# A change to a kernel

A Trainium2 kernel in raw Bass. Each change is traced through the code before it is run; then its result is given, and at the end why.

## The inputs

The reference program's inputs, by name, type and shape:

~~~text
L0_attn_x: float32 [2, 512, 512]
L0_attn_Wq: float32 [512, 512]
L0_attn_Wk: float32 [512, 128]
L0_attn_Wv: float32 [512, 128]
L0_attn_Wo: float32 [512, 512]
L0_ffn_w1q: float32 [1376, 128]
L0_ffn_a1: float32 [2, 512]
L0_ffn_b1: float32 [1376, 2]
L0_ffn_w3q: float32 [1376, 128]
L0_ffn_a3: float32 [2, 512]
L0_ffn_b3: float32 [1376, 2]
L0_ffn_w2q: float32 [512, 344]
L0_ffn_a2: float32 [2, 1376]
L0_ffn_b2: float32 [512, 2]
L1_attn_wq: float32 [512, 4096]
L1_attn_wk: float32 [512, 1024]
L1_attn_wv: float32 [512, 1024]
L1_attn_wo: float32 [4096, 512]
L1_ffn_w_gate_up: float32 [2752, 512]
L1_ffn_w_down: float32 [512, 1376]
~~~

## The kernel

This version passes the check below. Parts that the changes do not touch are left out, as marked.

~~~python
from contextlib import ExitStack
import concourse.bass as bass
from concourse import mybir
F32 = mybir.dt.float32
F32R = mybir.dt.float32r
BF16 = mybir.dt.bfloat16
ALU = mybir.AluOpType
ACT = mybir.ActivationFunctionType
AX_X = mybir.AxisListType.X
P = 128
B, T, D = 2, 512, 512
KT = D // P
NT = B * T // P
QT = T // P
NG, HPG = 8, 4
# ... lines 16 to 25 left out
class LayerNorm:
    RING = 3
    INVERSES = 5
    def __init__(self, nc, m, ctx, name, banks, folded=False, fresh=False, stats=False, first=0, count=NT, ring=RING,
                 row=None, turns=None, wrap=NT, to=None, parted=None):
        sb = lambda n, shape: ctx.enter_context(nc.sbuf_tensor(f"{name}_{n}", shape, F32))
        sem = lambda n: m.once(nc.alloc_semaphore(f"{name}_{n}"))
        self.nc, self.m, self.folded, self.fresh = nc, m, folded, fresh
        self.first, self.count, self.ring, self.wrap = first, count, ring, wrap
        self.parted = parted or [range(first, first + count)]
# ... lines 36 to 57 left out
    def scales(self, dve):
        self.variances(dve)
        self.inverses(dve)
    def variances(self, dve, part=0):
        nc, m = self.nc, self.m
        tiles = self.parted[part]
        if self.stats:
            for t in tiles:
                if self.fresh:
                    dve.wait_ge(m.x_loaded[t], 16)
                last = nc.vector.bn_stats(m.stats[:, t, :], m.x[:, t, :])
            self.link(dve, last)
        for t in tiles:
            last = nc.vector.bn_aggr(self.mv[:, t, :], m.stats[:, t, :])
        self.link(dve, last)
        self.link(dve, nc.vector.tensor_scalar(self.mine(self.ve, part), self.mine(self.mv[:, :, 1], part), EPS, None, ALU.add))
        assert self.steps == self.moments + part * (self.moments + self.INVERSES)
    def inverses(self, dve, part=0):
        nc = self.nc
        ve, sd, y0, y1, y2, rstd = (self.mine(x, part) for x in (self.ve, self.sd, self.y0, self.y1, self.y2, self.rstd))
        dve.wait_ge(self.root, part + 1)
        self.link(dve, nc.vector.reciprocal(y0, sd))
        self.link(dve, nc.vector.tensor_tensor(y1, y0, y0, ALU.mult))
        self.link(dve, nc.vector.tensor_tensor(y2, y1, ve, ALU.mult))
        self.link(dve, nc.vector.tensor_scalar(y1, y2, -0.5, 1.5, ALU.mult, ALU.add))
        self.link(dve, nc.vector.tensor_tensor(rstd, y0, y1, ALU.mult))
    def all_tiles(self):
        return range(self.first, self.first + self.count)
# ... lines 86 to 88 left out
    def parts(self, dve):
        self.scales(dve)
        self.rows(dve, 0)
        self.rows(dve, 1)
        for t in range(self.count):
            if t + 2 < self.count:
                self.rows(dve, t + 2)
            self.low(dve, t)
    def rows(self, dve, t):
        nc, m = self.nc, self.m
        n = self.ring
        if t >= n:
            dve.wait_ge(self.turned, t - n + 1)
        x = self.first + t
        made = nc.vector.tensor_scalar(self.row[:, t % self.ring, :], m.x[:, x, :], self.mv[:, x, 0:1],
                                       self.rstd[:, x:x + 1], ALU.subtract, ALU.mult)
        if self.folded:
            made.then_inc(self.row_made, 1)
            dve.wait_ge(self.row_made, t + 1)
            made = nc.vector.tensor_reduce(self.quarter[:, t % self.ring, :],
                                           self.row[:, t % self.ring, :].rearrange("p (k n) -> p n k", k=KT), AX_X, ALU.add)
        made.then_inc(self.row_ready, 1)
    def low(self, dve, t):
        nc, m = self.nc, self.m
        dve.wait_ge(self.hi_done, t + 1)
        nc.vector.tensor_tensor(self.h_lo[:, :, self.tokens(t)],
                                self.bank[t % len(self.bank)][:, :].rearrange("p (k n) -> p k n", k=KT),
                                self.h_hi[:, :, self.tokens(t)].bitcast(F32), ALU.subtract).then_inc(self.lo_done, 1)
        if self.folded:
            dve.wait_ge(self.f_hi_done, t + 1)
            nc.vector.tensor_tensor(m.f_lo[:, self.tokens(t)], self.fbank[t % self.ring][:, 0:P],
                                    m.f_hi[:, self.tokens(t)].bitcast(F32), ALU.subtract).then_inc(self.lo_done, 1)
# ... lines 121 to 123 left out
    def high(self, act, t):
        nc, m = self.nc, self.m
        act.wait_ge(self.turned, t + 1)
        nc.scalar.activation(self.h_hi[:, :, self.tokens(t)],
                             self.bank[t % len(self.bank)][:, :].rearrange("p (k n) -> p k n", k=KT), ACT.Copy).then_inc(self.hi_done, 1)
        if self.folded:
            nc.scalar.activation(m.f_hi[:, self.tokens(t)], self.fbank[t % self.ring][:, 0:P],
                                 ACT.Copy).then_inc(self.f_hi_done, 1)
    def turn(self, pe, t):
        nc, m = self.nc, self.m
        if t == 0:
            pe.wait_ge(m.fetched, m.fetched_all)
        pe.wait_ge(self.row_ready, t + 1)
        n = self.ring
        if t >= n:
            self.wait(pe, t - n + 1)
        for k in range(KT):
            last = nc.tensor.transpose(self.bank[t % len(self.bank)][:, k * P:(k + 1) * P],
                                       self.row[:, t % self.ring, k * P:(k + 1) * P], m.ident[:, :])
        if self.folded:
            last = nc.tensor.transpose(self.fbank[t % self.ring][:, 0:P], self.quarter[:, t % self.ring, :], m.ident[:, :])
        last.then_inc(self.turned, 1)
# ... lines 146 to 149 left out
AHEAD = 4
# ... lines 151 to 176 left out
def attention1(nc, m, inp, fresh, ahead):
# ... lines 178 to 181 left out
    NC = 6
    V = NC - 1
# ... lines 184 to 187 left out
    LAST = 2 * NG - 1
    with ExitStack() as ctx:
        sb = lambda n, shape, dt=F32: ctx.enter_context(nc.sbuf_tensor(f"a1_{n}", shape, dt))
        ps = lambda n: ctx.enter_context(nc.psum_tensor(f"a1_{n}", [P, 512], F32))
        sem = lambda n: ctx.enter_context(nc.semaphore(f"a1_{n}"))
        next_w = [x.rearrange("p (r n) -> p r n", r=NRAW) for x in m.w_split]
        w_hi, w_lo = (x.rearrange("p (c k n) -> p c k n", c=NC, k=KT) for x in m.w_split)
        wo_hi, wo_lo = sb("wo_hi", [P, HPG, D], F32R), sb("wo_lo", [P, HPG, D], F32R)
        p_hi, p_lo = sb("p_hi", [P, B, NC, T], F32R), sb("p_lo", [P, B, NC, T], F32R)
# ... lines 197 to 206 left out
        done = 0 if fresh else QT
        ln = LayerNorm(nc, m, ctx, "n2", score, fresh=fresh, stats=True, first=done, count=NT - done, row=prob[1])
        next_ln = LayerNorm(nc, m, ctx, "n3a", None, count=QT, ring=2, row=rot_a, turns=[xo[(XO_FIRST + XO_ALL * LAST + k) % 2] for k in LN_LAST])
        tables, stats_made = sem("tables"), sem("stats_made")
# ... lines 211 to 218 left out
        split = 0 if fresh else AHEAD
# ... lines 220 to 227 left out
        def turn_v_bank(u):
            return xo[xo_at(u - 1, TURN_V) % 2] if u else xo[NC % 2]
# ... lines 230 to 237 left out
        def _(sp):
            def load(g, k):
                n = 10 * g + k - NRAW_A
                if n >= 0:
                    if n % 10 < NC:
                        sp.wait_ge(w_ready, NC * (n // 10) + n % 10 + 1)
                    else:
                        sp.wait_ge(wo_ready, HPG * (n // 10) + n % 10 - NC + 1)
                load_attention_piece(sp, m, inp, g, k)
            for g in range(NG):
                for k in range(NC + HPG):
                    if g or k >= NRAW_A or fresh:
                        load(g, k)
                    if g == 0 and k == NRAW_A - 1:
                        sp.dma_start(m.rope1[:, :, :], m.rope1_in).then_inc(tables, 16)
            if ahead:
                sp.wait_ge(w_ready, NC * NG)
# ... lines 255 to 259 left out
        def _(pe):
# ... lines 261 to 264 left out
            def project(u, c):
                g, b = u // 2, u % 2
                bank = x_bank(u, c)
                pe.wait_ge(w_ready, NC * g + c + 1)
# ... lines 269 to 278 left out
                else:
                    pe.wait_ge(added, QT * (u - 1) + c - 3)
                tok = slice(b * T, (b + 1) * T)
                for k in range(KT):
                    last = three(bank[:, :], w_hi[:, c, k, :], w_lo[:, c, k, :], m.h_hi[:, k, tok], m.h_lo[:, k, tok],
                                 k == 0, k == KT - 1)
                last.then_inc(x_made, 1)
            def turn_v(u):
                pe.wait_ge(v_read, u + 1)
                pe.wait_ge(rotated, 5 * (u + 1))
                bank = turn_v_bank(u)
                for t in range(QT):
                    last = nc.tensor.transpose(bank[:, t * P:(t + 1) * P], raw_v[:, t * P:(t + 1) * P], m.ident[:, :])
                last.then_inc(v_turned, 1)
            def scores(u, i, bank):
                b, n, per, e = u % 2, (i + 1) * P, HPG // S_BANKS[i], S_ALL * u + S_CUM[i] + bank
                if i == 0:
                    pe.wait_ge(p_ready, 5 * (u + 1))
                if e >= NS:
                    pe.wait_ge(exped, heads_done(e - NS))
                out, q = score[e % NS], slice(i * P, (i + 1) * P)
                for h in range(per):
                    c = 1 + bank * per + h
                    last = three(out[:, h * n:(h + 1) * n], p_hi[:, b, c, q], p_lo[:, b, c, q], p_hi[:, b, 0, 0:n],
                                 p_lo[:, b, 0, 0:n], h == 0, h == per - 1)
                last.then_inc(scored, 1)
            def turn(u, i, j):
                n = J_ALL * u + J_CUM[i] + j
                if j == 0:
                    pe.wait_ge(normed, 2 * (QT * u + i + 1))
                if n >= 2:
                    pe.wait_ge(ring_read, n - 1)
                for h in range(HPG):
                    last = nc.tensor.transpose(ring[n % 2][:, h * P:(h + 1) * P],
                                               prob[i % 2][:, h, j * P:(j + 1) * P], m.ident[:, :])
                last.then_inc(turned, 1)
            def weigh(u, i, j):
                n, b = J_ALL * u + J_CUM[i] + j, u % 2
                pe.wait_ge(ring_read, n + 1)
                if j == 0:
                    if i == 0:
                        pe.wait_ge(v_ready, u + 1)
                    if QT * u + i >= 1:
                        pe.wait_ge(c_ready, QT * u + i)
                v = slice(j * P, (j + 1) * P)
                last = three(cbank[:, :], p_hi[:, b, V, v], p_lo[:, b, V, v], pt_hi[:, n % NPT, :], pt_lo[:, n % NPT, :],
                             j == 0, j == i)
                last.then_inc(pt_used, 1)
            def out_project(u, i):
                g = u // 2
                pe.wait_ge(c_ready, QT * u + i + 1)
                if i < 2:
                    if u < LAST:
                        pe.wait_ge(rotated, 5 * (u + 1) + i + 3)
                    elif i == 1:
                        pe.wait_ge(added, QT * u + 1)
                elif i == 2:
                    pe.wait_ge(rotated, 5 * (u + 2)) if u < LAST else pe.wait_ge(added, QT * u + 2)
                elif u < LAST:
                    pe.wait_ge(added, QT * u + 3)
                else:
                    next_ln.wait(pe, 3)
                bank = out_bank(u, i)
                for h in range(HPG):
                    if u % 2 == 0 and i == 0:
                        pe.wait_ge(wo_ready, HPG * g + h + 1)
                    last = three(bank[:, :], c_hi[:, i % 2, h * P:(h + 1) * P], c_lo[:, i % 2, h * P:(h + 1) * P],
                                 wo_hi[:, h, :], wo_lo[:, h, :], h == 0, h == HPG - 1)
# ... lines 347 to 360 stand in the diff
                if now:
                    turn(u, 1, 1)
                    scores(u, 3, 1)
                    weigh(u, 0, 0)
# ... lines 365 to 380 stand in the diff
                    scores(u, 3, 3)
                    if tail:
                        pe.wait_ge(added, QT * u)
                        next_ln.turn(pe, 0)
                    weigh(u, 2, 0)
                    weigh(u, 2, 1)
                    out_project(u, 1)
                    if tail:
                        next_ln.wait(pe, 1)
# ... lines 390 to 395 stand in the diff
                if more:
                    project(u + 1, V)
                if now:
                    turn(u, 3, 1)
                    turn(u, 3, 2)
                    out_project(u, 2)
                    turn(u, 3, 3)
                    if tail:
                        next_ln.wait(pe, 2)
                        next_ln.turn(pe, 2)
                        pe.wait_ge(added, QT * u + 3)
                        next_ln.turn(pe, 3)
                if u < 0:
                    ln.wait(pe, ln.count)
                if more:
                    scores(u + 1, 0, 0)
                    scores(u + 1, 1, 0)
                    scores(u + 1, 1, 1)
                if now:
                    weigh(u, 3, 0)
                    weigh(u, 3, 1)
                    weigh(u, 3, 2)
                    weigh(u, 3, 3)
                if more:
                    scores(u + 1, 2, 0)
                    turn_v(u + 1)
                    turn(u + 1, 0, 0)
                    scores(u + 1, 2, 1)
                    scores(u + 1, 2, 2)
                if now:
                    out_project(u, 3)
                if more:
                    turn(u + 1, 1, 0)
                    scores(u + 1, 2, 3)
                if then:
                    project(u + 2, 0)
                if more:
                    scores(u + 1, 3, 0)
        @block.vector
        def _(dve):
            def maxima(u, i, bank):
                per, n, e = HPG // S_BANKS[i], (i + 1) * P, S_ALL * u + S_CUM[i] + bank
                dve.wait_ge(scored, e + 1)
                if bank == 0 and QT * u + i >= 2:
                    dve.wait_ge(exped, 16 * u + 4 * i - 4)
                for h in range(per):
                    at = bank * per + h
                    last = masked_maximum(nc, m, score[e % NS][:, h * n:(h + 1) * n], n, nmax[:, i % 2, at:at + 1])
                last.then_inc(maxed, 1)
            def normalise(u, i, pair):
                dve.wait_ge(exped, 16 * u + 4 * i + 2 * (pair + 1))
                heads = slice(2 * pair, 2 * pair + 2)
                nc.vector.reciprocal(rinv[:, i % 2, heads], rsum[:, i % 2, heads]).then_inc(inverted, 1)
                dve.wait_ge(inverted, 2 * (QT * u + i) + pair + 1)
                for h in (2 * pair, 2 * pair + 1):
                    pr = prob[i % 2][:, h, 0:(i + 1) * P]
                    last = nc.vector.tensor_scalar(pr, pr, rinv[:, i % 2, h:h + 1], None, ALU.mult)
                last.then_inc(normed, 1)
            def low(u, i, j):
                n = J_ALL * u + J_CUM[i] + j
                dve.wait_ge(pt_hi_done, n + 1)
                nc.vector.tensor_tensor(pt_lo[:, n % NPT, :], ring[n % 2][:, :],
                                        pt_hi[:, n % NPT, :].bitcast(F32), ALU.subtract).then_inc(ring_read, 1)
            def head_low(u, i):
                dve.wait_ge(c_hi_done, QT * u + i + 1)
                nc.vector.tensor_tensor(c_lo[:, i % 2, :], cbank[:, :], c_hi[:, i % 2, :].bitcast(F32),
                                        ALU.subtract).then_inc(c_ready, 1)
            def rotate(u, c):
                dve.wait_ge(x_made, NC * u + c + 1)
                n = 5 * u + c
                if n >= 2:
                    dve.wait_ge(p_ready, n - 1)
                r, q = x_bank(u, c), 2 * (c > 0)
                nc.vector.tensor_tensor(rot_a[:, c % 2, :], r[:, :], m.rope1[:, q, :], ALU.mult)
                nc.vector.tensor_tensor(rot_b[0:64, c % 2, :], r[64:128, :], m.rope1[64:128, q + 1, :], ALU.mult)
                nc.vector.tensor_tensor(rot_b[64:128, c % 2, :], r[0:64, :], m.rope1[0:64, q + 1, :],
                                        ALU.mult).then_inc(rotated, 1)
            def v_low(u):
                dve.wait_ge(v_hi_done, u + 1)
                nc.vector.tensor_tensor(p_lo[:, u % 2, V, :], turn_v_bank(u)[:, :], p_hi[:, u % 2, V, :].bitcast(F32),
                                        ALU.subtract).then_inc(v_ready, 1)
            def add_out(u, i):
                n = QT * u + i
                dve.wait_ge(outed, (QT + HPG - 1) * u + (i + 1 if i < QT - 1 else QT + HPG - 1))
                xt = m.x[:, (u % 2) * QT + i, :]
                nc.vector.tensor_tensor(xt, out_bank(u, i)[:, :], xt, ALU.add).then_inc(added, 1)
# ... lines 482 to 491 stand in the diff
                if now:
                    normalise(u, 3, 0)
                    normalise(u, 3, 1)
                    low(u, 2, 2)
                    if tail:
                        dve.wait_ge(stats_made, QT)
                        next_ln.scales(dve)
                        next_ln.rows(dve, 0)
                        next_ln.rows(dve, 1)
                    add_out(u, 1)
                    if tail:
                        next_ln.low(dve, 0)
# ... lines 504 to 509 stand in the diff
                    low(u, 3, 1)
                    low(u, 3, 2)
                    if tail:
                        next_ln.low(dve, 1)
                        next_ln.rows(dve, 3)
                    add_out(u, 2)
                    low(u, 3, 3)
                    if tail:
                        next_ln.low(dve, 2)
                        next_ln.low(dve, 3)
                if more:
                    maxima(u + 1, 0, 0)
                    maxima(u + 1, 1, 0)
                    maxima(u + 1, 1, 1)
                    normalise(u + 1, 0, 0)
                    normalise(u + 1, 0, 1)
                    normalise(u + 1, 1, 0)
                if now:
                    head_low(u, 3)
                if more:
                    maxima(u + 1, 2, 0)
                    normalise(u + 1, 1, 1)
                    low(u + 1, 0, 0)
                    v_low(u + 1)
                    maxima(u + 1, 2, 1)
                if now:
                    add_out(u, 3)
                if more:
                    maxima(u + 1, 2, 2)
                    maxima(u + 1, 2, 3)
                    normalise(u + 1, 2, 0)
                    normalise(u + 1, 2, 1)
                    low(u + 1, 1, 0)
                if then:
                    rotate(u + 2, 0)
                if more:
                    head_low(u + 1, 0)
                    low(u + 1, 1, 1)
                if then:
                    rotate(u + 2, 1)
                if more:
                    low(u + 1, 2, 0)
                    maxima(u + 1, 3, 0)
                    maxima(u + 1, 3, 1)
                if then:
                    rotate(u + 2, 2)
                if more:
                    head_low(u + 1, 1)
                    maxima(u + 1, 3, 2)
                    low(u + 1, 2, 1)
                if then:
                    rotate(u + 2, 3)
                if more:
                    add_out(u + 1, 0)
                    maxima(u + 1, 3, 3)
        @block.scalar
        def _(act):
            def exponentials(u, i, heads):
                per = HPG // S_BANKS[i]
                for h in heads:
                    e = S_ALL * u + S_CUM[i] + h // per
                    act.wait_ge(maxed, e + 1)
                    if h == 0 and QT * u + i >= 2:
                        s = QT * u + i - 2
                        act.wait_ge(turned, J_ALL * (s // QT) + J_CUM[s % QT] + s % QT + 1)
                    if h == 0 and u == 0 and i == 1:
                        act.wait_ge(ln.turned, ln.count)
                    n = (i + 1) * P
                    nc.scalar.activation(prob[i % 2][:, h, 0:n], score[e % NS][:, (h % per) * n:(h % per + 1) * n], ACT.Exp,
                                         bias=nmax[:, i % 2, h:h + 1], scale=-1.0, accum_out=rsum[:, i % 2, h:h + 1],
                                         ).then_inc(exped, 1)
            def high(u, i, j):
                n = J_ALL * u + J_CUM[i] + j
                act.wait_ge(turned, n + 1)
                if n >= NPT:
                    act.wait_ge(pt_used, n - NPT + 1)
                nc.scalar.activation(pt_hi[:, n % NPT, :], ring[n % 2][:, :], ACT.Copy).then_inc(pt_hi_done, 1)
            def head_high(u, i):
                act.wait_ge(pt_used, J_ALL * u + J_CUM[i] + i + 1)
                if QT * u + i >= 2:
                    s = QT * u + i - 2
                    act.wait_ge(outed, (QT + HPG - 1) * (s // QT) + (s % QT + 1 if s % QT < QT - 1 else QT + HPG - 1))
                nc.scalar.activation(c_hi[:, i % 2, :], cbank[:, :], ACT.Copy).then_inc(c_hi_done, 1)
            def read_v(u):
                act.wait_ge(x_made, NC * (u + 1))
                if u >= 1:
                    act.wait_ge(v_turned, u)
                nc.scalar.activation(raw_v[:, :], x_bank(u, V)[:, :], ACT.Copy).then_inc(v_read, 1)
            def part_high(u, c):
                act.wait_ge(summed, 5 * u + c + 1)
                nc.scalar.activation(p_hi[:, u % 2, c, :], rot_a[:, c % 2, :], ACT.Copy).then_inc(p_hi_done, 1)
            def v_high(u):
                act.wait_ge(v_turned, u + 1)
                nc.scalar.activation(p_hi[:, u % 2, V, :], turn_v_bank(u)[:, :], ACT.Copy).then_inc(v_hi_done, 1)
            def weights_high(g, c):
                slot, landed, count = piece(g, c)
                act.wait_ge(landed, count)
                if g >= 1:
                    act.wait_ge(x_made, NC * (2 * g - 1) + c + 1)
                nc.scalar.activation(w_hi[:, c, :, :], m.raw[:, slot, :].rearrange("p (k n) -> p k n", k=KT),
                                     ACT.Copy).then_inc(w_hi_done, 1)
            def next_weights_high(p):
                act.wait_ge(m.loaded[p], 16 * (m.loads_before[p] + 1))
                act.wait_ge(x_made, NC * 2 * NG)
                nc.scalar.activation(feed_forward_piece(next_w[0], 0, p), feed_forward_piece(m.raw, 0, p),
                                     ACT.Copy).then_inc(m.f1_w_hi_done, 1)
            def out_weights_high(g, h):
                slot, landed, count = piece(g, NC + h)
                act.wait_ge(landed, count)
                if g >= 1:
                    act.wait_ge(outed, (QT + HPG - 1) * (2 * g - 1) + QT + h)
                nc.scalar.activation(wo_hi[:, h, :], m.raw[:, slot, :], ACT.Copy).then_inc(wo_hi_done, 1)
            if not done:
# ... lines 623 to 635 stand in the diff
                late, early = u % 2 and 1 <= u < LAST, u % 2 == 0 and u + 2 < 2 * NG
                tail = ahead and not more
                if now:
                    exponentials(u, 2, [0])
                if fresh_out:
                    out_weights_high(g, 0)
                if late:
                    weights_high(g + 1, 3)
                if tail:
                    next_weights_high(0)
                if now:
                    high(u, 1, 0)
                    exponentials(u, 2, [1, 2, 3])
                if late:
                    weights_high(g + 1, 4)
                if tail:
                    next_weights_high(1)
                if fresh_out:
                    out_weights_high(g, 1)
                    out_weights_high(g, 2)
                if now:
                    head_high(u, 0)
                if fresh_out:
                    out_weights_high(g, 3)
                if now:
                    high(u, 1, 1)
                if late:
                    weights_high(g + 1, 5)
                if tail:
                    next_weights_high(2)
                if more:
# ... lines 667 to 680 stand in the diff
                    weights_high(g + 1, 0)
                if now:
                    high(u, 2, 2)
                    exponentials(u, 3, [3])
                if early:
# ... lines 686 to 691 stand in the diff
                        next_ln.high(act, 0)
                    high(u, 3, 0)
                    head_high(u, 2)
                if more:
                    part_high(u + 1, 4)
                if now:
                    high(u, 3, 1)
                    high(u, 3, 2)
                if tail:
                    next_ln.high(act, 1)
                if more:
                    read_v(u + 1)
                if now:
                    high(u, 3, 3)
                if tail:
                    next_ln.high(act, 2)
                    next_ln.high(act, 3)
                if more:
                    exponentials(u + 1, 0, range(HPG))
                    exponentials(u + 1, 1, [0, 1, 2])
                if now:
                    head_high(u, 3)
                if more:
                    exponentials(u + 1, 1, [3])
                    v_high(u + 1)
                if early:
                    weights_high(g + 1, 2)
                if more:
                    high(u + 1, 0, 0)
        @block.gpsimd
        def _(pool):
            def part_sum(u, c):
                pool.wait_ge(rotated, 5 * u + c + 1)
                nc.gpsimd.tensor_tensor(rot_a[:, c % 2, :], rot_a[:, c % 2, :], rot_b[:, c % 2, :],
                                        ALU.add).then_inc(summed, 1)
            def part_low(u, c):
                pool.wait_ge(p_hi_done, 5 * u + c + 1)
                nc.gpsimd.tensor_tensor(p_lo[:, u % 2, c, :], rot_a[:, c % 2, :], p_hi[:, u % 2, c, :].bitcast(F32),
                                        ALU.subtract).then_inc(p_ready, 1)
            def weights_low(g, c):
                pool.wait_ge(w_hi_done, NC * g + c + 1)
                nc.gpsimd.tensor_tensor(w_lo[:, c, :, :], m.raw[:, piece(g, c)[0], :].rearrange("p (k n) -> p k n", k=KT),
                                        w_hi[:, c, :, :].bitcast(F32), ALU.subtract).then_inc(w_ready, 1)
            def out_weights_low(g, h):
                pool.wait_ge(wo_hi_done, HPG * g + h + 1)
                nc.gpsimd.tensor_tensor(wo_lo[:, h, :], m.raw[:, piece(g, NC + h)[0], :],
                                        wo_hi[:, h, :].bitcast(F32), ALU.subtract).then_inc(wo_ready, 1)
            for c in range(split, NC):
                weights_low(0, c)
            for u in range(-1, 2 * NG):
                g, more = u // 2, u + 1 < 2 * NG
                late, early = u % 2 and 1 <= u < LAST, u % 2 == 0 and u + 2 < 2 * NG
                if more:
                    part_sum(u + 1, 0)
                    part_low(u + 1, 0)
                    part_sum(u + 1, 1)
                if late:
                    weights_low(g + 1, 5)
                if ahead and not more:
                    for p in range(3):
                        pool.wait_ge(m.f1_w_hi_done, p + 1)
                        nc.gpsimd.tensor_tensor(feed_forward_piece(next_w[1], 0, p), feed_forward_piece(m.raw, 0, p),
                                                feed_forward_piece(next_w[0], 0, p).bitcast(F32),
                                                ALU.subtract).then_inc(m.f1_w_ready, 1)
                if u % 2 == 0:
                    out_weights_low(g, 2)
                    out_weights_low(g, 3)
                if more:
# ... lines 760 to 765 left out
                if early:
# ... lines 767 to 772 left out
                if early:
# ... lines 774 to 796 left out
def project0(nc, m, inp, fresh):
# ... lines 798 to 804 left out
    with ExitStack() as ctx:
        sb = lambda n, shape, dt=F32: ctx.enter_context(nc.sbuf_tensor(f"p0_{n}", shape, dt))
        ps = lambda n: ctx.enter_context(nc.psum_tensor(f"p0_{n}", [P, 512], F32))
        sem = lambda n: m.once(nc.alloc_semaphore(f"p0_{n}"))
# ... lines 809 to 816 left out
        ln = LayerNorm(nc, m, ctx, "n0", [ps(f"turned{k}") for k in range(LayerNorm.RING)], fresh=fresh, wrap=H0_TILES, to=(m.h0_hi, m.h0_lo),
                       parted=PARTS, row=ln_rows.rearrange("p (r d) -> p r d", d=D))
        loaded, tables = [sem(f"loaded{k}") for k in range(KT)], sem("tables")
# ... lines 820 to 824 left out
        def _(sp):
            def load_x(first, count):
                sp.dma_start(m.x[:, first:first + count, :], m.x_in[:, first:first + count, :]).then_inc(m.x_loaded[first], 16)
# ... lines 828 to 838 left out
            for to, of in ((m.cos0, "c_cos0"), (m.sin0, "c_sin0"), (m.nsin0, "c_nsin0")):
                sp.dma_start(to[:, :, :], inp[of]).then_inc(tables, 16)
# ... lines 841 to 845 left out
        def _(pe):
# ... lines 847 to 854 left out
            ln.turn(pe, 0)
            ln.turn(pe, 1)
# ... lines 857 to 868 left out
            ln.turn(pe, 2)
# ... lines 870 to 873 left out
            ln.turn(pe, 3)
# ... lines 875 to 878 left out
            for t in range(2, NT):
# ... lines 880 to 889 left out
                if t + 2 < NT:
                    ln.turn(pe, t + 2)
        @block.scalar
        def _(act):
            def high(t):
                r = rot_a[t % 2]
                act.wait_ge(summed, 2 * t + 1)
                nc.scalar.activation(m.q2[t][:, :, 0:4:2, :], twice(r[:, 0:QW]), ACT.Copy,
                                     scale=float(HD0) ** -0.5).then_inc(hi_done, 1)
                act.wait_ge(summed, 2 * t + 2)
                nc.scalar.activation(m.k2[t][:, :, 0:2, :], twice(r[:, QW:QW + KW]), ACT.Copy).then_inc(hi_done, 1)
            def weights_high(k):
                act.wait_ge(loaded[k], 16)
                nc.scalar.activation(w_hi[:, k, :], raw_w[k], ACT.Copy).then_inc(w_hi_done, 1)
# ... lines 904 to 907 left out
            weights_high(0)
            ln.high(act, 0)
            weights_high(1)
            ln.high(act, 1)
            weights_high(2)
            weights_high(3)
# ... lines 914 to 931 left out
        def _(dve):
            def low(t):
                dve.wait_ge(hi_done, 2 * t + 1)
                query_low(nc, m, t, rot_a[t % 2]).then_inc(q_ready, 1)
# ... lines 936 to 940 left out
            ln.variances(dve, 0)
            fill(0)
            fill(1)
            ln.inverses(dve, 0)
            ln.rows(dve, 0)
            ln.rows(dve, 1)
# ... lines 947 to 950 left out
            ln.low(dve, 0)
            ln.low(dve, 1)
            ln.variances(dve, 1)
            ln.inverses(dve, 1)
            ln.rows(dve, 2)
            ln.rows(dve, 3)
            fill(6)
            fill(7)
            ln.variances(dve, 2)
            ln.low(dve, 2)
            ln.inverses(dve, 2)
            ln.variances(dve, 3)
            ln.inverses(dve, 3)
            ln.rows(dve, 4)
            dve.wait_ge(tables, 16 * 3)
            for t in range(NT):
# ... lines 967 to 971 left out
                if t >= 2:
                    low(t - 1)
                if t >= 1 and t + 4 < NT:
                    ln.rows(dve, t + 4)
# ... lines 976 to 981 left out
                if t == 0:
                    ln.low(dve, 3)
                if t == 1:
                    low(0)
                if 2 <= t < NT - 2:
                    ln.low(dve, t + 2)
# ... lines 988 to 1019 left out
def attend0(nc, m, inp):
# ... lines 1021 to 1036 left out
    done = m.hand_over()
    with ExitStack() as ctx:
        sb = lambda n, shape, dt=F32: ctx.enter_context(nc.sbuf_tensor(f"a0_{n}", shape, dt))
        ps = lambda n: ctx.enter_context(nc.psum_tensor(f"a0_{n}", [P, 512], F32))
        sem = lambda n: m.once(nc.alloc_semaphore(f"a0_{n}"))
# ... lines 1042 to 1056 left out
        next_ln = LayerNorm(nc, m, ctx, "n1a", None, count=QT, ring=1, turns=[None])
# ... lines 1058 to 1070 left out
        nc.clear_and_free_semaphores(done)
# ... lines 1072 to 1083 left out
        def _(pe):
            count = {"score": 0}
# ... lines 1086 to 1092 left out
            def claim_score():
                count["score"] += 1
                if count["score"] > NS:
                    pe.wait_ge(score_read, count["score"] - NS)
                return score[(count["score"] - 1) % NS]
# ... lines 1098 to 1124 left out
            def scores(u, i, x, bank):
# ... lines 1126 to 1137 left out
                scored_by[QT * u + i] = count["score"]
# ... lines 1139 to 1202 left out
            def turn_rows(t):
# ... lines 1204 to 1208 left out
                turned_at[t] = (out, count["score"])
# ... lines 1210 to 1316 left out
        def _(dve):
            count = {"score": 0}
            def next_score():
                count["score"] += 1
                dve.wait_ge(scored, count["score"])
                return score[(count["score"] - 1) % NS]
# ... lines 1323 to 1378 left out
            def low(t):
                dve.wait_ge(c_hi_done, t + 1)
                nc.vector.tensor_tensor(c_lo[:, t % 2, :, :], qkbank[:, :].rearrange("p (k n) -> p k n", k=KT),
                                        c_hi[:, t % 2, :, :].bitcast(F32), ALU.subtract).then_inc(c_ready, 1)
            def add_tile(t):
                nc.vector.tensor_tensor(m.x[:, t, :], next_score()[:, :], m.x[:, t, :], ALU.add).then_inc(score_read, 1)
                dve.wait_ge(score_read, count["score"])
# ... lines 1386 to 1404 left out
            for u in range(-1, NU + 1):
# ... lines 1406 to 1410 left out
                if u == NU - 1:
                    dve.wait_ge(stats_made, QT)
                    next_ln.variances(dve)
                maxima(u, 2, 0, 0)
                maxima(u, 2, 0, 1)
                if first is not None:
                    low(first)
                maxima(u, 2, 0, 2)
                maxima(u, 2, 0, 3)
                if tail:
                    low(QT)
                take_heads(u - 1, 2)
                if tail:
# ... lines 1424 to 1426 left out
                    low(QT + 1)
                    add_tile(QT + 1)
                    low_row(3)
                    low(QT + 2)
# ... lines 1431 to 1437 left out
                if u == NU - 1:
                    next_ln.inverses(dve)
# ... lines 1440 to 1442 left out
                if first is not None:
                    low(first + 1)
# ... lines 1445 to 1455 left out
                if tail:
                    add_tile(QT + 2)
                    low(QT + 3)
# ... lines 1459 to 1498 left out
            def high(u, i, x, j):
                if not live(u):
                    return
                mm = weight_at(u, i, x, j)
                act.wait_ge(exped, mm + 1)
                if mm >= NP:
                    act.wait_ge(weighed, mm - NP + 1)
                nc.scalar.activation(p_hi[:, mm % NP, :], prob[:, mm % NE, :], ACT.Copy).then_inc(p_hi_done, 1)
# ... lines 1507 to 1656 left out
def feed_forward0(nc, m, inp, ahead):
# ... lines 1658 to 1664 left out
    done = m.hand_over()
    with ExitStack() as ctx:
        sb = lambda n, shape, dt=F32: ctx.enter_context(nc.sbuf_tensor(f"f0_{n}", shape, dt))
        ps = lambda n: ctx.enter_context(nc.psum_tensor(f"f0_{n}", [P, 512], F32))
        sem = lambda n: m.once(nc.alloc_semaphore(f"f0_{n}"))
# ... lines 1670 to 1682 left out
        ln = LayerNorm(nc, m, ctx, "n1", out, first=QT, count=QT, ring=2)
        next_ln = LayerNorm(nc, m, ctx, "n2a", [gbank[1]], count=QT, ring=1, row=ln.row)
# ... lines 1685 to 1698 left out
        nc.clear_and_free_semaphores(done)
# ... lines 1700 to 1717 left out
        def _(act):
            def weights_high(n):
                act.wait_ge(w_loaded[n], 16)
                nc.scalar.activation(gate_up_part(w_hi, n), gate_up_raw(m, n), ACT.Copy).then_inc(m.w_hi_done, 1)
# ... lines 1722 to 1747 left out
            for b in range(B):
                for n in range(NM):
# ... lines 1750 to 1755 left out
                    if b == 0 and n == 2:
                        weights_high(2)
                        weights_high(3)
                    if b == 0 and n == 3:
                        weights_high(4)
                        weights_high(5)
# ... lines 1762 to 1838 left out
        def _(dve):
# ... lines 1840 to 1882 left out
            ln.variances(dve)
# ... lines 1884 to 1886 left out
            for b in range(B):
                for n in range(NM):
# ... lines 1889 to 1891 left out
                    if b == 0 and 1 <= n <= QT:
                        ln.low(dve, n - 1)
                    if b == 0 and n == 0:
                        ln.inverses(dve)
                    if b == 0 and n < QT:
                        ln.rows(dve, n)
# ... lines 1898 to 1905 left out
                    if ahead and b and n == FIRST - 2:
                        dve.wait_ge(stats_made, QT)
                        next_ln.variances(dve)
                    if ahead and b and n == FIRST - 1:
                        next_ln.inverses(dve)
                    if ahead and b and 0 <= n - FIRST < QT:
                        next_ln.low(dve, n - FIRST)
                    if ahead and b and 0 <= n + 1 - FIRST < QT:
                        next_ln.rows(dve, n + 1 - FIRST)
# ... lines 1915 to 1926 left out
        def _(pe):
# ... lines 1928 to 2010 left out
            for b in range(B):
                for n in range(NM):
# ... lines 2013 to 2029 left out
                    if b == 0 and 1 <= n <= QT:
                        ln.turn(pe, n - 1)
# ... lines 2032 to 2037 left out
                    if ahead and b and 0 <= n - FIRST < QT:
                        next_ln.turn(pe, n - FIRST)
# ... lines 2040 to 2043 left out
def feed_forward1(nc, m, inp, fresh, x_out):
# ... lines 2045 to 2047 left out
    with ExitStack() as ctx:
        sb = lambda n, shape, dt=F32: ctx.enter_context(nc.sbuf_tensor(f"f1_{n}", shape, dt))
        ps = lambda n: ctx.enter_context(nc.psum_tensor(f"f1_{n}", [P, 512], F32))
        sem = lambda n: ctx.enter_context(nc.semaphore(f"f1_{n}"))
# ... lines 2052 to 2057 left out
        done = 0 if fresh else QT
        ln = LayerNorm(nc, m, ctx, "n3", out, fresh=fresh, stats=True, first=done, count=NT - done)
# ... lines 2060 to 2085 left out
        def _(pe):
# ... lines 2087 to 2116 left out
            early = 0 if done else QT + 2
            for t in range(early):
                ln.turn(pe, t)
            if not done:
                ln.wait(pe, QT)
            for s in range(ALL):
                up(s, 0)
                if s == 0:
                    for t in range(early, ln.count):
                        ln.turn(pe, t)
                up(s, 1)
                if s == 1:
                    ln.wait(pe, ln.count)
# ... lines 2130 to 2133 left out
        def _(act):
            def weights_high(s, p):
                n = 3 * s + p
                act.wait_ge(m.loaded[n % NRAW], 16 * (m.loads_before[n % NRAW] + n // NRAW + 1))
                if s >= 2:
                    if p < 2:
                        act.wait_ge((gated, upped)[p], s - 1)
                    else:
                        wait_down(act, s - 2)
                nc.scalar.activation(piece(w_hi, s, p), piece(raw, s, p), ACT.Copy).then_inc(w_hi_done, 1)
            if not done:
                ln.roots(act)
            if done:
                ln.roots(act)
            if fresh:
                for p in range(3):
                    weights_high(0, p)
            for t in range(ln.count):
                ln.high(act, t)
            for s in range(ALL):
                w = tiles[s % NM][1]
                if s + 1 < ALL:
                    weights_high(s + 1, 0)
                    weights_high(s + 1, 1)
# ... lines 2158 to 2161 left out
                if s + 1 < ALL:
                    weights_high(s + 1, 2)
# ... lines 2164 to 2168 left out
        def _(dve):
# ... lines 2170 to 2174 left out
            ln.parts(dve)
# ... lines 2176 to 2196 left out
def program(nc, inp, out, phases=("attn0", "ffn0", "attn1", "ffn1")):
    with ExitStack() as ctx:
        sb = lambda n, shape, dt=F32: ctx.enter_context(nc.sbuf_tensor(n, shape, dt))
        sem = lambda n: ctx.enter_context(nc.semaphore(n))
# ... lines 2201 to 2236 left out
        if "attn0" in phases:
            scope, ssb, fresh = stage("attn0")
            with scope:
                m.q2 = [rows.rearrange("p (h s n) -> p h s n", s=4, n=HD0) for rows in query_rows]
                m.k2 = [rows.rearrange("p (g s n) -> p g s n", s=4, n=HD0) for rows in key_rows]
# ... lines 2242 to 2244 left out
                rows = (NG * HPG + NG) * HD0
                m.rot_b = [late[:, k * rows:(k + 1) * rows] for k in range(2)]
                m.late_a, m.late_b = late[:, 2 * rows:3 * rows], m.rot_b[(NT - 1) % 2]
# ... lines 2248 to 2251 left out
                tables, width = m.mask_w[:, P:T - P], QT * HD0 // 2
                m.cos0, m.sin0, m.nsin0 = (tables[:, k * width:(k + 1) * width].rearrange("p (t n) -> p t n", t=QT)
# ... lines 2254 to 2280 left out
class Memory:
# ... lines 2282 to 2286 left out
    def hand_over(self):
        done, self.counted = self.counted, []
        return done
def laid_out(inputs):
# ... lines 2291 to 2296 left out
    def filled(x, parts, width):
        x = np.ascontiguousarray(x).reshape(parts, -1, x.shape[-1])
        gap = np.zeros((parts, width - x.shape[1], x.shape[2]), x.dtype)
        return np.concatenate([x, gap], axis=1).reshape(parts * width, x.shape[2])
# ... lines 2301 to 2360 left out
~~~

## The check

Each version is built for the chip and then run in the instruction-level simulator with its race detector on. The run must end, and the outputs must be finite and agree with the reference within bounds. A version can fail by a data race, a semaphore race, a deadlock, NaN or inf, wrong values, a read of memory that it has not written, or a refusal by the build. The simulator fills memory that was never written with NaN and refuses most reads of bytes that still belong to an earlier tile.

## Change 1, to the kernel above

~~~diff
--- before.py
+++ after.py
@@ -347,14 +347,11 @@
                     if i == QT - 1 and h < HPG - 1:
                         last.then_inc(outed, 1)
                 last.then_inc(outed, 1)
-            early = 0 if done else QT + 2
-            for t in range(early):
-                ln.turn(pe, t)
             if not done:
+                for t in range(ln.count):
+                    ln.turn(pe, t)
                 ln.wait(pe, QT)
             project(0, 0)
-            for t in range(early, ln.count):
-                ln.turn(pe, t)
             for u in range(-1, 2 * NG):
                 now, more, then = u >= 0, u + 1 < 2 * NG, u + 2 < 2 * NG
                 tail = ahead and not more
@@ -365,16 +362,22 @@
                     scores(u, 3, 2)
                 if more:
                     project(u + 1, 1)
+                if u < 0 and done:
+                    ln.turn(pe, 0)
                 if now:
                     turn(u, 2, 0)
                     weigh(u, 1, 0)
                 if more:
                     project(u + 1, 2)
+                if u < 0 and done:
+                    ln.turn(pe, 1)
                 if now:
                     turn(u, 2, 1)
                     weigh(u, 1, 1)
                 if more:
                     project(u + 1, 3)
+                if u < 0 and done:
+                    ln.turn(pe, 2)
                 if now:
                     turn(u, 2, 2)
                     out_project(u, 0)
@@ -390,6 +393,8 @@
                         next_ln.turn(pe, 1)
                 if more:
                     project(u + 1, 4)
+                if u < 0 and done:
+                    ln.turn(pe, 3)
                 if now:
                     turn(u, 3, 0)
                     weigh(u, 2, 2)
@@ -482,10 +487,25 @@
                 if u == 2 * NG - 2:
                     dve.wait_ge(added, n + 1)
                     nc.vector.bn_stats(m.stats[:, (u % 2) * QT + i, :], xt).then_inc(stats_made, 1)
-            ln.parts(dve)
-            dve.wait_ge(tables, 16)
-            for c in range(V - 1):
-                rotate(0, c)
+            if not done:
+                ln.parts(dve)
+                dve.wait_ge(tables, 16)
+                for c in range(V - 1):
+                    rotate(0, c)
+            else:
+                ln.variances(dve)
+                dve.wait_ge(tables, 16)
+                rotate(0, 0)
+                ln.inverses(dve)
+                rotate(0, 1)
+                ln.rows(dve, 0)
+                ln.rows(dve, 1)
+                rotate(0, 2)
+                ln.rows(dve, 2)
+                ln.low(dve, 0)
+                rotate(0, 3)
+                ln.rows(dve, 3)
+                ln.low(dve, 1)
             for u in range(-1, 2 * NG):
                 now, more, then = u >= 0, u + 1 < 2 * NG, u + 2 < 2 * NG
                 tail = ahead and not more
@@ -504,6 +524,9 @@
                         next_ln.rows(dve, 2)
                 if more:
                     rotate(u + 1, 4)
+                if u < 0 and done:
+                    ln.low(dve, 2)
+                    ln.low(dve, 3)
                 if now:
                     low(u, 3, 0)
                     head_low(u, 2)
@@ -623,13 +646,11 @@
                 ln.roots(act)
             if done:
                 ln.roots(act)
-            for t in range(ln.count):
-                ln.high(act, t)
-                if t == 0:
-                    for c in range(split, NC - 1):
-                        weights_high(0, c)
-                if t == 2:
-                    weights_high(0, NC - 1)
+            if not done:
+                for t in range(ln.count):
+                    ln.high(act, t)
+            for c in range(split, NC - 1):
+                weights_high(0, c)
             for u in range(-1, 2 * NG):
                 now, more = u >= 0, u + 1 < 2 * NG
                 g, fresh_out = u // 2, now and u % 2 == 0
@@ -667,14 +688,20 @@
                     part_high(u + 1, 0)
                 if now:
                     high(u, 2, 0)
+                if u < 0:
+                    weights_high(0, NC - 1)
                 if more:
                     part_high(u + 1, 1)
+                if u < 0 and done:
+                    ln.high(act, 0)
                 if now:
                     high(u, 2, 1)
                     head_high(u, 1)
                     exponentials(u, 3, [0])
                 if more:
                     part_high(u + 1, 2)
+                if u < 0 and done:
+                    ln.high(act, 1)
                 if now:
                     exponentials(u, 3, [1, 2])
                 if early:
@@ -686,6 +713,9 @@
                     weights_high(g + 1, 1)
                 if more:
                     part_high(u + 1, 3)
+                if u < 0 and done:
+                    ln.high(act, 2)
+                    ln.high(act, 3)
                 if now:
                     if tail:
                         next_ln.roots(act)
~~~

### Trace

1. Diff hunks in order.
- PE, 347: a fresh run now does all `ln.turn` calls up front. A run with `done` no longer turns before the unit loop; `project(0, 0)` stays. Touches the `score` banks, `prob[1]` rows, `row_ready`, `turned`.
- PE, 365 and 390: for `u < 0 and done`, `ln.turn(pe, 0..3)` goes after `project(0, 1)`, `(0, 2)`, `(0, 3)`, `(0, 4)`.
- DVE, 482: a run with `done` splits `ln.parts` into variances, inverses, rows and lows, interleaved with `rotate(0, 0..3)`.
- DVE, 504: `ln.low` 2 and 3 follow `rotate(0, 4)`.
- ACT, 623: `ln.high` stays before the loop only when fresh. `weights_high(0, c)` for c in `range(split, NC - 1)` stays before the loop; piece `NC - 1` leaves it.
- ACT, 667: at `u < 0`, `weights_high(0, NC - 1)` follows `part_high(u + 1, 0)`; `ln.high` 0 and 1 follow `part_high` 1 and 2. Semaphores `w_hi_done`, `hi_done`.
- ACT, 686: `ln.high` 2 and 3 follow `part_high(u + 1, 3)`.
- The Pool block is not altered.

2. PE order with `done` = 4, `ln.count` = 4, ring 3. The sequence is project 0, project 1, turn 0, project 2, turn 1, project 3, turn 2, project 4, turn 3, project 5, then `ln.wait(pe, ln.count)`. Turn t waits `row_ready` ≥ t + 1. Turn 3 also runs `self.wait(pe, 1)`, whose body is left out; `low(0)` is the likely partner. The bank waits of `project` for u = 0 are also left out (269 to 278).

3. DVE order with `done`. `variances`, `tables` ≥ 16, `rotate(0, 0)` with `x_made` ≥ 1, `inverses` with `root` ≥ 1, `rotate(0, 1)` with `x_made` ≥ 2, rows 0 and 1, `rotate(0, 2)`. Does DVE hold back what PE needs for turn 0? `rows(0)` comes after `rotate(0, 1)`, which needs only project 1, and project 1 precedes turn 0. That pair is acyclic. `rotate(0, 2)` has n = 2 and waits `p_ready` ≥ 1; `rotate(0, 3)` waits `p_ready` ≥ 2. `rows(3)` waits `turned` ≥ 1, which turn 0 gives. So DVE now depends on Pool's `part_low(0, 0)` early on, as it already did for `rotate(0, 2)` before.

4. Does the read of `mv` and `rstd` in `rows` still follow their writes? `inverses` is complete through its `link` chain before `rows(0)`, and `rotate(0, 1)` writes `rot_a` and `rot_b` only. The `link` body is left out, but each call stands around the same instructions as in `scales`.

5. ACT order at the start. For `done`, `split` = `AHEAD` = 4, so the pre-loop range is `range(4, 5)`: only `weights_high(0, 4)`. For a fresh run it is c = 0..4. In both cases piece 5 (`NC - 1`, the V weights) is no longer converted before the loop.

6. ACT at u = -1: `now` is False and `more` is True. `late` needs `1 <= u` and `early` needs `u % 2 == 0`; -1 % 2 is 1, so both are off. The first printed calls that run are therefore `part_high(0, 0)`, then `weights_high(0, 5)`, then `part_high(0, 1)`. `part_high(0, 0)` begins with `act.wait_ge(summed, 5 * u + c + 1)`, which is `summed` ≥ 1. Question: who raises `summed` to 1?

7. The only printed increment is in `part_sum`: `ALU.add).then_inc(summed, 1)`, on Pool. Its order there is unchanged:
`for c in range(split, NC): weights_low(0, c)` comes first, and then, inside the unit loop, `part_sum(u + 1, 0)`. With `split` = 4 the loop gives c = 4 and c = 5; fresh gives 0 to 5. Both include c = 5.

8. `weights_low(0, 5)` begins `pool.wait_ge(w_hi_done, NC * g + c + 1)`, which is `w_hi_done` ≥ 6. By this numbering pieces 0 to 5 of group 0 account for counts 1 to 6, and `weights_low(1, 0)` waits for 7. For `done`, the four pieces made ahead account for 4 (the code that carries that count across is left out), `weights_high(0, 4)` makes 5, and the sixth increment is `weights_high(0, 5)`. For fresh, five calls make 5 and the sixth is the same call.

9. Putting the waits together:
- ACT stands at `summed` ≥ 1 in front of `weights_high(0, 5)`.
- Pool stands at `w_hi_done` ≥ 6 in front of `part_sum(0, 0)`.
Could an engine pass its wait and run the later instruction? Each engine has its own instruction stream and the Trainium skill (PSUM page) states that ScalarE and GpSimdE queues are strict FIFO, so neither later instruction can overtake. Could the sixth count come from elsewhere? If an earlier phase had supplied a sixth, the old code's `weights_high(0, 5)` would have made a seventh, and `weights_low(1, 0)` would have been released without its own piece. The printed numbering excludes that.

10. Check against the old order: before the change, `weights_high(0, NC - 1)` ran at `t == 2` of the pre-loop `ln.high` loop, ahead of any `part_high`. So Pool got count 6 without a `summed` wait on ACT. The move is what puts `part_high(0, 0)` ahead of it, and no hunk moves `weights_low(0, 5)` behind `part_sum(0, 0)`.

11. What else stops. DVE completes `rotate(0, 0)` and `rotate(0, 1)`, since pieces 0 and 1 are ready on a `done` run, and reaches `rotate(0, 2)`, where `p_ready` ≥ 1 never comes because `part_low(0, 0)` is behind Pool's wait. PE may issue turn 0 and turn 1 and then starves on `row_ready` 3 or a bank wait. None of these can supply `summed` or `w_hi_done`.

12. Remaining places, briefly. `ln.high(act, 0)` waits `turned` ≥ 1 and `low(0)` waits `hi_done` ≥ 1; those would be acyclic were Pool running, since turn 0 needs only `rows(0)`. `ln` rows in `prob[1]` are guarded by `act.wait_ge(ln.turned, ln.count)` before the first write at i = 1. The `score` banks are guarded by `ln.wait(pe, ln.count)` before `scores(u + 1, 0, 0)`. No other fault shows before the stop.

13. Weighing: the ACT–Pool cycle is on constants, present for both `fresh` and `done`, and independent of timing. Any race would need progress past it. The version is expected to stop for ever, with ACT in `part_high(0, 0)` and Pool in `weights_low(0, 5)`.

Verdict before the run: it deadlocks (chance of passing: 3 in 100).

### Result

The version deadlocked.

~~~text
DeadlockException: Deadlock detected!
simulate(): machine quiescent with 43 timeline(s) still parked — deadlock:
  core 0 I-11939: parked on SemWait { wait: SyncWait { sync_type: semaphore, id: 208, ant_name: Some("a1_p_ready"), wait_mode: sem_ge_imm, wait_value: Some(1), wait_reg: None }, receive_overhead_ns: 7 }
  core 0 I-14128: parked on SemWait { wait: SyncWait { sync_type: semaphore, id: 207, ant_name: Some("a1_summed"), wait_mode: sem_ge_imm, wait_value: Some(1), wait_reg: None }, receive_overhead_ns: 8 }
[cut]
~~~

## Trying a fix

Step 9 found it: `a1_summed` ≥ 1 (id 208 is `a1_p_ready`, id 207 this) is ACT's `part_high(0, 0)`; `a1_p_ready` ≥ 1 is DVE's `rotate(0, 2)`, step 11. Pool's wait is cut. The repair is to convert piece 5 before `part_high(0, 0)`; the pre-loop range does.

~~~diff
--- before.py
+++ after.py
@@ -650,5 +650,5 @@
                 for t in range(ln.count):
                     ln.high(act, t)
-            for c in range(split, NC - 1):
+            for c in range(split, NC):
                 weights_high(0, c)
             for u in range(-1, 2 * NG):
@@ -689,6 +689,4 @@
                 if now:
                     high(u, 2, 0)
-                if u < 0:
-                    weights_high(0, NC - 1)
                 if more:
                     part_high(u + 1, 1)
~~~

`weights_high(0, 5)` waits only for its landed piece, so `w_hi_done` reaches 6 and Pool goes on to `part_sum(0, 0)`. The count stays the same. The interleaved turns, rows, highs and lows look acyclic: `rows(3)` needs turn 0, turn 3 likely needs `low(0)`, and `ln.high(act, 0)` needs only `summed` 2 before it. The main risk is a race that the stop hid, in the left-out bank waits of `project`; it seems small. Chance of passing: 87 in 100.

The patched version passed the check.

The run confirms the order cure in the simulator; the patched version was not run on a chip. The patch cures the fault and gives up only the later place of `weights_high(0, 5)`, behind `part_high(0, 0)`. The forecast's "needs only `summed` 2 before it" is false: `ln.high(act, 0)` itself waits for `turned` ≥ 1, and the weight calls ahead wait for landed pieces. Its "likely" on turn 3 rests on the left-out `self.wait`.

## Why change 1 failed

An increment that another engine needs before it can raise a count must not stand behind a wait for that count. The rule comes from the code's waits and from the Trainium skill's PSUM page, by which ScalarE and GpSimdE queues are strict FIFO. Before the change, the call at `t == 2` in the loop over `ln.high` came ahead of the unit loop. A chip would be expected to hang too (not run).

The trace in hindsight. The verdict before the run was right. Steps 6 to 9 decided it and hold, and step 11 foresaw the vector engine stopped at `p_ready` ≥ 1.

Step 12's "turn 0 needs only `rows(0)`" is too strong: `turn` also waits for `m.fetched` when t is 0, and `project(0, 1)` stands ahead of turn 0 on PE. The verdict does not rest on it. Step 13's "Any race would need progress past it" is too strong as well: by step 11 the vector engine runs two rotations and may let PE issue turns before the stop, so a race among those would not need it.

Step 2 rested on the left-out body of `self.wait`, step 4 on the left-out `link`, and step 8 on the left-out code that carries the first four counts over. The deadlock fits step 9's argument that no sixth increment came from elsewhere. The pass of the patched version supports step 12's finding of no second fault.

To carry over. When a producing call is moved behind another call on the same in-order queue, follow that call's wait to its producer and check that neither the producer's engine nor an engine that it waits for must first have the moved call's increment.
